# A change to a kernel

A Trainium2 kernel in Tile. Each change is traced through the code before it is run; then its result is given, and at the end why.

## The inputs

From the reference program:

~~~python
kernel_name = 'mk_prb_d1_jaxref_r4_6372e9'
_drawn_inputs = setup_inputs
def setup_inputs(seed: int=0):
    np.random.seed(seed)
    _w = jnp.asarray
    def _L0_attn_setup():
        import jax, jax.numpy as jnp
        import numpy as np
        EMBED_DIM = 256
        NUM_HEADS = 16
        HEAD_DIM = EMBED_DIM // NUM_HEADS
        NUM_FEATS = 64
        YAT_EPS = 0.1
        BATCH = 4
        SEQ = 1024
        def _spherical_features(x, projection):
            x_norm = x / (jnp.linalg.norm(x, axis=-1, keepdims=True) + 1e-08)
            proj = jnp.einsum('bhsd,hfd->bhsf', x_norm, projection)
            return jax.nn.relu(proj) + YAT_EPS
        key = jax.random.key(seed)
        ks = jax.random.split(key, 6)
        s = 1.0 / np.sqrt(EMBED_DIM)
        return {'x': jax.random.normal(ks[0], (BATCH, SEQ, EMBED_DIM), jnp.float32), 'Wq': jax.random.normal(ks[1], (EMBED_DIM, EMBED_DIM), jnp.float32) * s, 'bq': jnp.zeros((EMBED_DIM,), jnp.float32), 'Wk': jax.random.normal(ks[2], (EMBED_DIM, EMBED_DIM), jnp.float32) * s, 'bk': jnp.zeros((EMBED_DIM,), jnp.float32), 'Wv': jax.random.normal(ks[3], (EMBED_DIM, EMBED_DIM), jnp.float32) * s, 'bv': jnp.zeros((EMBED_DIM,), jnp.float32), 'Wo': jax.random.normal(ks[4], (EMBED_DIM, EMBED_DIM), jnp.float32) * s, 'bo': jnp.zeros((EMBED_DIM,), jnp.float32), 'projection': jax.random.normal(ks[5], (NUM_HEADS, NUM_FEATS, HEAD_DIM), jnp.float32)}
    _L0_attn_in = _L0_attn_setup()
    def _L0_ffn_setup():
        import jax, jax.numpy as jnp
        import numpy as np
        NUM_EXPERTS = 8
        TOP_K = 2
        CAP_RATIO = 1.25
        INIT_STD = 0.02
        key = jax.random.key(seed)
        k1, k2, k3, k4 = jax.random.split(key, 4)
        B, T, H, F = (4, 512, 256, 1024)
        x = jax.random.normal(k1, (B, T, H), jnp.float32)
        router_w = jax.random.normal(k2, (NUM_EXPERTS, H), jnp.float32) * INIT_STD
        w1 = jax.random.normal(k3, (NUM_EXPERTS, H, F), jnp.float32) * INIT_STD
        w2 = jax.random.normal(k4, (NUM_EXPERTS, F, H), jnp.float32) * INIT_STD
        return {'x': x, 'router_w': router_w, 'w1': w1, 'w2': w2}
    _L0_ffn_in = _L0_ffn_setup()
    _d = {'L0_attn_x': _L0_attn_in['x'], 'L0_attn_Wq': _L0_attn_in['Wq'], 'L0_attn_bq': _L0_attn_in['bq'], 'L0_attn_Wk': _L0_attn_in['Wk'], 'L0_attn_bk': _L0_attn_in['bk'], 'L0_attn_Wv': _L0_attn_in['Wv'], 'L0_attn_bv': _L0_attn_in['bv'], 'L0_attn_Wo': _L0_attn_in['Wo'], 'L0_attn_bo': _L0_attn_in['bo'], 'L0_attn_projection': _L0_attn_in['projection'], 'L0_ffn_router_w': _L0_ffn_in['router_w'], 'L0_ffn_w1': _L0_ffn_in['w1'], 'L0_ffn_w2': _L0_ffn_in['w2']}
    _x0 = _d['L0_attn_x']
    _d['L0_attn_x'] = jax.random.normal(jax.random.fold_in(jax.random.key(seed), 1), (8, 1024, 256), dtype=_x0.dtype)
    del _x0
    return _d
def setup_inputs(seed=0):
    import zlib
    import numpy as np
    out = dict(_drawn_inputs(seed))
    spreads = {'L0_attn_bq': (0.0, 0.8),
     'L0_attn_bk': (0.0, 0.8),
     'L0_attn_bv': (0.0, 0.1),
     'L0_attn_bo': (0.0, 0.1)}
    factors = {'L0_attn_Wq': 5.889, 'L0_attn_Wk': 5.289, 'L0_attn_Wv': 2.89, 'L0_attn_projection': 8.0}
    for name, (base, spread) in spreads.items():
        noise = np.random.default_rng([zlib.crc32(name.encode()), seed]).standard_normal(out[name].shape)
        drawn = base * np.exp(spread * noise) if base else spread * noise
        out[name] = jnp.asarray(drawn.astype(out[name].dtype))
    for name, factor in factors.items():
        out[name] = (out[name] * factor).astype(out[name].dtype)
    return out
~~~

## The kernel

This version passes the check below.

~~~python
from contextlib import ExitStack
import concourse.bass as bass
import concourse.tile as tile
from concourse.ap import dram_disjoint_views
from concourse import mybir
from concourse.engine_type import EngineType
from concourse.masks import make_identity
from concourse._compat import with_exitstack
F32 = mybir.dt.float32
F32R = mybir.dt.float32r
BF16 = mybir.dt.bfloat16
I32 = mybir.dt.int32
AF = mybir.ActivationFunctionType
ALU = mybir.AluOpType
AX = mybir.AxisListType
P = 128
B, S, D = 8, 1024, 256
NTOK = B * S
H, HD, NF = 16, 16, 64
E, FF = 8, 1024
CAP = int(1.25 * NTOK * 2 / E) + 1
TPE = -(-CAP // P)
SLOTS = TPE * P
TPH = 4
HB = NTOK // (TPH * P)
QKV_N = 3 * D + E
RT = 8
DUMP = 4 * P
NV1 = 9
NKP = 3
KACT = True
QDVE = False
NFC = FF // P
T1 = 16
DLY = (0.5, 1.5, 0.5)
OB = 1
SKEW = 2
SYNC = mybir.DependencyInfo(mybir.DependencyClass.Sync, mybir.DependencyReason.DATA)
@with_exitstack
def kernel_body(
    ctx: ExitStack,
    tc: tile.TileContext,
    x: bass.AP,
    xT: bass.AP,
    wf: bass.AP,
    bqk: bass.AP,
    bv: bass.AP,
    Wo: bass.AP,
    bo: bass.AP,
    proj: bass.AP,
    w1: bass.AP,
    w2: bass.AP,
    out: bass.AP,
):
    nc = tc.nc
    dram = ctx.enter_context(tc.tile_pool(name="dram", bufs=1, space=bass.MemoryType.DRAM))
    xn_d = dram.tile([NTOK + DUMP, D], F32, name="xn_d")
    tbl = dram.tile([E * SLOTS, 2], I32, name="tbl")
    const = ctx.enter_context(tc.tile_pool(name="const", bufs=1))
    ident = const.tile([P, P], F32, name="ident")
    make_identity(nc, ident)
    cnt_f = const.tile([P, E], F32, name="cnt_f")
    nc.vector.memset(cnt_f, 0.0)
    def split(dst_hi, dst_lo, src, neg=False, hi_eng=None):
        sc = -1.0 if neg else 1.0
        nc.scalar.mul(dst_hi, src, sc)
        if neg:
            nc.vector.scalar_tensor_tensor(
                dst_lo, src, -1.0, dst_hi.bitcast(F32), ALU.mult, ALU.subtract
            )
        else:
            nc.vector.tensor_tensor(dst_lo, src, dst_hi.bitcast(F32), ALU.subtract)
    psA = ctx.enter_context(tc.tile_pool(name="psA", bufs=2, space=bass.MemoryType.PSUM))
    psB = ctx.enter_context(tc.tile_pool(name="psB", bufs=5, space=bass.MemoryType.PSUM))
    psC = ctx.enter_context(tc.tile_pool(name="psC", bufs=1, space=bass.MemoryType.PSUM))
    nc.scalar.preload_act_table_set("natural_log_exp_and_others")
    tblv = dram_disjoint_views(tbl, 2 * RT)
    outv = dram_disjoint_views(out, 4)
    cstack = ctx.enter_context(ExitStack())
    astack = ctx.enter_context(ExitStack())
    cc = cstack.enter_context(tc.tile_pool(name="cc", bufs=1))
    keep = cstack.enter_context(tc.tile_pool(name="keep", bufs=6))
    ac = astack.enter_context(tc.tile_pool(name="ac", bufs=1, side="right"))
    wk = astack.enter_context(tc.tile_pool(name="wk", bufs=2, side="right"))
    def rsqrt(dst, v, n, tag):
        l = wk.tile([P, n], F32, tag=tag + "l", name="rs_l")
        nc.scalar.activation(l, v, AF.Ln)
        r = wk.tile([P, n], F32, tag=tag + "r", name="rs_r")
        nc.scalar.activation(r, l, AF.Exp, scale=-0.5)
        t = wk.tile([P, n], F32, tag=tag + "t", name="rs_t")
        nc.vector.tensor_tensor(t, r, r, ALU.mult)
        nc.vector.scalar_tensor_tensor(t, t, -0.5, v, ALU.mult, ALU.mult)
        nc.vector.scalar_tensor_tensor(dst, t, 1.5, r, ALU.add, ALU.mult)
    lns = {}
    def tiles(ap, hb):
        return ap[hb * TPH * P : (hb + 1) * TPH * P, :].rearrange("(t p) d -> p t d", p=P)
    def stage_l(hb):
        xt = wk.tile([P, TPH, D], F32, tag="xt", name="xt", bufs=3)
        nc.sync.dma_start(xt, tiles(x, hb))
        st = wk.tile([P, TPH, 6], F32, tag="st", name="st")
        mv = wk.tile([P, TPH, 2], F32, tag="mv", name="mv")
        for t in range(TPH):
            nc.vector.bn_stats(st[:, t, :], xt[:, t, :])
            nc.vector.bn_aggr(mv[:, t, :], st[:, t, :])
        ve = wk.tile([P, TPH], F32, tag="ve", name="ve")
        nc.vector.tensor_scalar(ve, mv[:, :, 1], 1e-5, None, ALU.add)
        rstd = keep.tile([P, TPH], F32, tag="rstd", name="rstd")
        rsqrt(rstd, ve, TPH, "ln")
        nmr = keep.tile([P, TPH], F32, tag="nmean", name="nmean")
        nc.vector.scalar_tensor_tensor(nmr, mv[:, :, 0], -1.0, rstd, ALU.mult, ALU.mult)
        lns[hb] = rstd, nmr
        yield 0.5
        for t in range(TPH):
            nc.scalar.activation(
                xt[:, t, :], xt[:, t, :], AF.Identity, bias=nmr[:, t : t + 1], scale=rstd[:, t : t + 1]
            )
        nc.sync.dma_start(tiles(xn_d, hb), xt)
        yield 0.5
    whi = ac.tile([P, 2, QKV_N], F32R, name="whi")
    wlo = ac.tile([P, 2, QKV_N], F32R, name="wlo")
    bbc = ac.tile([P, 2 * D], F32, name="bbc")
    ufull = ac.tile([P, P], BF16, name="ufull")
    ustr = ac.tile([P, P], BF16, name="ustr")
    wexp = ac.tile([P, RT, E], F32, name="wexp")
    v1s = [ac.tile([P, H, 32], F32, name=f"v1_{i}") for i in range(NV1)]
    kps = [ac.tile([P, H, NF + 1], F32, name=f"kp_{i}") for i in range(NKP)]
    wohi = cc.tile([P, 2, D], F32R, name="wohi")
    wolo = cc.tile([P, 2, D], F32R, name="wolo")
    bobc = cc.tile([P, D], F32, name="bobc")
    phi = cc.tile([P, 4, D], F32R, name="phi")
    plo = cc.tile([P, 4, D], F32R, name="plo")
    c01 = cc.tile([P, 1], F32, name="c01")
    nums = [cc.tile([P, 8, 32], F32, name=f"num_{i}") for i in range(2)]
    dens = [cc.tile([P, 8, 32], F32, name=f"den_{i}") for i in range(2)]
    qts = {}
    kvp = {}
    nds = {}
    lgs = {}
    ents = {}
    qks = {}
    def rows(hb, tp):
        xw = wk.tile([P, 2, 2 * P], F32, tag="xw", name="xw", bufs=2)
        xhi = wk.tile([P, 2, 2 * P], F32R, tag="xhi", name="xhi", bufs=3)
        xlo = wk.tile([P, 2, 2 * P], F32R, tag="xlo", name="xlo", bufs=2)
        r0 = (hb * TPH + 2 * tp) * P
        nc.sync.dma_start(xw, xT[:, r0 : r0 + 2 * P].rearrange("(k p) n -> p k n", p=P))
        split(xhi, xlo, xw)
        xts[hb, tp] = xhi, xlo
    xts = {}
    def stage_a(hb):
        if hb == 0:
            rows(0, 0)
        b, hh = divmod(hb, 2)
        rstd = lns[hb][0]
        qk = wk.tile([P, TPH, 2 * D], F32, tag="qk", name="qk", bufs=3)
        if hh == 0:
            lgs[b] = wk.tile([P, RT, E], F32, tag="lg", name="lg")
        lg = lgs[b]
        ss = wk.tile([P, TPH, 2 * H], F32, tag="ss", name="ss")
        for tp in range(TPH // 2):
            xhi, xlo = xts.pop((hb, tp))
            for i in range(2):
                if i == 1 and tp == 0:
                    rows(hb, 1)
                    yield 0.4
                if i == 0 and tp == 1 and hb + 1 < HB:
                    rows(hb + 1, 0)
                    yield 0.4
                t = 2 * tp + i
                pqk = psB.tile([P, 512], F32, tag="mm", name="pqk")
                pv = psB.tile([P, 512], F32, tag="mm", name="pv")
                n = 0
                for k in range(2):
                    for a, w in ((xhi, whi), (xhi, wlo), (xlo, whi)):
                        c = slice(i * P, (i + 1) * P)
                        nc.tensor.matmul(pqk, a[:, k, c], w[:, k, 0:512], start=n == 0, stop=n == 5)
                        nc.tensor.matmul(pv[:, : D + E], a[:, k, c], w[:, k, 512:], start=n == 0, stop=n == 5)
                        n += 1
                    yield 1.0
                r = rstd[:, t : t + 1]
                nc.vector.scalar_tensor_tensor(qk[:, t, :], pqk, r, bbc, ALU.mult, ALU.add)
                v1 = v1s[(hb * TPH + t) % NV1]
                nc.scalar.mul(v1[:, :, 0:HD], pv[:, :D].rearrange("p (h d) -> p h d", d=HD), r)
                nc.scalar.mul(lg[:, hh * TPH + t, :], pv[:, D : D + E], r)
                sq = wk.tile([P, 512], F32, tag="sq", name="sq")
                nc.scalar.activation(sq, qk[:, t, :], AF.Square)
                nc.vector.tensor_reduce(
                    ss[:, t, :], sq.rearrange("p (h d) -> p h d", d=HD), axis=AX.X, op=ALU.add
                )
        sv = ss.rearrange("p t h -> p (t h)")
        nc.vector.tensor_scalar(sv, sv, 1e-30, None, ALU.max)
        rs = wk.tile([P, TPH * 2 * H], F32, tag="rs", name="rs")
        rsqrt(rs, sv, TPH * 2 * H, "nm")
        rn = wk.tile([P, TPH, 2 * H], F32, tag="rn", name="rn")
        nv = rn.rearrange("p t h -> p (t h)")
        nc.scalar.activation(nv, rs, AF.Ln, scale=1e-8, bias=1.0)
        nc.scalar.activation(nv, nv, AF.Exp, scale=-1.0)
        nc.gpsimd.tensor_tensor(nv, nv, rs, ALU.mult)
        for g in (slice(H, 2 * H), slice(0, H)):
            for t in range(TPH):
                q3 = qk[:, t, :].rearrange("p (h d) -> p h d", d=HD)[:, g, :]
                nc.gpsimd.tensor_tensor(q3, q3, rn[:, t, g].unsqueeze(2).to_broadcast([P, H, HD]), ALU.mult)
        qks[hb] = qk
    with tc.tile_pool(name="ini", bufs=1) as ini:
        wst = ini.tile([P, 2, QKV_N], F32, name="wst")
        for k in range(2):
            nc.sync.dma_start(wst[:, k, :], wf[k * P : (k + 1) * P, :])
        one = ini.tile([P, P], F32, name="one")
        nc.vector.memset(one, 1.0 / D)
        rows(0, 0)
        l0 = stage_l(0)
        next(l0)
        for v1 in v1s:
            nc.gpsimd.memset(v1, 0.0)
            nc.gpsimd.memset(v1[:, :, 16:17], 1.0)
        for kp in kps:
            nc.gpsimd.memset(kp[:, :, NF : NF + 1], 1.0)
        for c in (slice(0, 512), slice(512, QKV_N)):
            n = c.stop - c.start
            pm = psB.tile([P, 512], F32, tag="mm", name="pm")
            for k in range(2):
                nc.tensor.matmul(pm[:, :n], one, wst[:, k, c], start=k == 0, stop=k == 1)
            for k in range(2):
                nc.vector.tensor_tensor(wst[:, k, c], wst[:, k, c], pm[:, :n], ALU.subtract)
                split(whi[:, k, c], wlo[:, k, c], wst[:, k, c])
        nc.sync.dma_start(bbc, bqk.partition_broadcast(P))
        for _ in l0:
            pass
        for _ in stage_l(1):
            pass
        for _ in stage_a(0):
            pass
        prs = ini.tile([P, 4, D], F32, name="prs")
        nc.sync.dma_start(prs, proj)
        split(phi, plo, prs)
        wost = ini.tile([P, 2, D], F32, name="wost")
        nc.sync.dma_start(wost, Wo.rearrange("(k p) n -> p k n", p=P))
        nc.sync.dma_start(bobc, bo.partition_broadcast(P))
        bvc = ini.tile([P, 2], F32, name="bvc")
        nc.sync.dma_start(bvc, bv.rearrange("(k p) -> p k", p=P), allow_slow_non_contiguous=True)
        nc.vector.memset(c01, 0.1)
        for i in range(2):
            nc.gpsimd.memset(nums[i], 0.0)
            nc.gpsimd.memset(dens[i], 0.0)
        nc.vector.memset(ufull, 1.0)
        nc.gpsimd.memset(ustr, 0.0)
        nc.gpsimd.affine_select(
            ustr, ustr, pattern=[[-1, P]], compare_op=ALU.is_ge, fill=1.0, base=0, channel_multiplier=1
        )
        wexp_i = ini.tile([P, RT, E], I32, name="wexp_i")
        nc.gpsimd.iota(wexp_i, pattern=[[0, RT], [-1, E]], base=E, channel_multiplier=0)
        nc.vector.tensor_copy(wexp, wexp_i)
        tinit = ini.tile([P, E, TPE, 2], I32, name="tinit")
        nc.gpsimd.memset(tinit, 0)
        for t in range(TPE):
            nc.gpsimd.iota(
                tinit[:, :, t, 0], pattern=[[0, E]], base=NTOK + t % 4 * P, channel_multiplier=1
            )
        nc.sync.dma_start(tbl.rearrange("(e p t) c -> p e t c", e=E, p=P), tinit)
        zrow = ini.tile([P, 4, D], F32, name="zrow")
        nc.gpsimd.memset(zrow, 0.0)
        for a in (xn_d, out):
            nc.sync.dma_start(a[NTOK : NTOK + DUMP, :].rearrange("(t p) d -> p t d", p=P), zrow)
        split(wohi, wolo, wost, neg=True)
        bvf = ini.tile([P, 2, P], F32, name="bvf")
        nc.vector.tensor_copy(bvf, bvc.unsqueeze(2).to_broadcast([P, 2, P]))
        pbv = psB.tile([P, 512], F32, tag="mm", name="pbv")
        for k in range(2):
            nc.tensor.matmul(pbv[:, :D], bvf[:, k, :], wost[:, k, :], start=k == 0, stop=k == 1)
        nc.vector.tensor_tensor(bobc, bobc, pbv[:, :D], ALU.add)
    wc = cstack.enter_context(tc.tile_pool(name="wc", bufs=2, reuse_waits="tile"))
    def stage_r(b):
        lg = lgs.pop(b)
        tok0 = b * RT * P
        N3 = [P, RT, E]
        def w3(name):
            return wk.tile(N3, F32, tag="r_" + name, name="r_" + name)
        def w2t(name):
            return wk.tile([P, RT], F32, tag="r_" + name, name="r_" + name)
        def bc(a):
            return a.unsqueeze(2).to_broadcast(N3)
        def pick(l, m, name):
            nc.vector.tensor_reduce(m, l, axis=AX.X, op=ALU.max)
            s = w3("s" + name)
            nc.vector.tensor_tensor(s, l, bc(m), ALU.is_equal)
            nc.vector.tensor_tensor(s, s, wexp, ALU.mult)
            iw = w2t("iw" + name)
            nc.vector.tensor_reduce(iw, s, axis=AX.X, op=ALU.max)
            oh = w3("oh" + name)
            nc.vector.tensor_tensor(oh, s, bc(iw), ALU.is_equal)
            return iw, oh
        m1, m2 = w2t("m1"), w2t("m2")
        iw1, oh1 = pick(lg, m1, "1")
        yield 1
        l2 = w3("l2")
        nc.vector.scalar_tensor_tensor(l2, oh1, -3.0e38, lg, ALU.mult, ALU.add)
        iw2, oh2 = pick(l2, m2, "2")
        yield 1
        ex = w3("ex")
        nc.vector.tensor_tensor(ex, lg, bc(m1), ALU.subtract)
        nc.scalar.activation(ex, ex, AF.Exp)
        se = w2t("se")
        nc.vector.tensor_reduce(se, ex, axis=AX.X, op=ALU.add)
        nc.vector.reciprocal(se, se)
        nc.vector.tensor_tensor(ex, ex, bc(se), ALU.mult)
        pr = wk.tile([P, 2, RT], F32, tag="r_pr", name="r_pr")
        tmp = w3("tmp")
        for i, oh in enumerate((oh1, oh2)):
            nc.vector.tensor_tensor(tmp, ex, oh, ALU.mult)
            nc.vector.tensor_reduce(pr[:, i, :], tmp, axis=AX.X, op=ALU.add)
        dn = w2t("dn")
        nc.vector.tensor_tensor(dn, pr[:, 0, :], pr[:, 1, :], ALU.add)
        nc.vector.reciprocal(dn, dn)
        ent = wk.tile([P, RT, 2, 2], I32, tag="r_ent", name="r_ent")
        nc.gpsimd.iota(ent[:, :, :, 0], pattern=[[P, RT], [0, 2]], base=tok0, channel_multiplier=1)
        for i in range(2):
            nc.vector.tensor_tensor(ent[:, :, i, 1].bitcast(F32), pr[:, i, :], dn, ALU.mult)
        yield 1
        am = wk.tile(N3, BF16, tag="r_am", name="r_am")
        nc.vector.tensor_tensor(am, oh1, oh2, ALU.add)
        pp = psA.tile([P, 512], F32, tag="tr", name="pp")
        W = (RT + 1) * E
        nc.tensor.matmul(pp[:, : RT * E], ustr, am.rearrange("p t e -> p (t e)"), start=True, stop=False, skip_group_check=True)
        for t in range(RT):
            n = RT - t
            nc.tensor.matmul(
                pp[:, (t + 1) * E : W].rearrange("p (n e) -> p n e", e=E),
                ufull,
                am[:, t : t + 1, :].to_broadcast([P, n, E]),
                start=False,
                stop=t == RT - 1,
                skip_group_check=True,
            )
        yield 1
        rk = w3("rk")
        nc.vector.tensor_tensor(
            rk,
            pp[:, : RT * E].rearrange("p (t e) -> p t e", e=E),
            cnt_f.unsqueeze(1).to_broadcast(N3),
            ALU.add,
        )
        nc.vector.tensor_tensor(cnt_f, cnt_f, pp[:, RT * E : W], ALU.add)
        rr = wk.tile([P, 2, RT], F32, tag="r_rr", name="r_rr")
        for i, oh in enumerate((oh1, oh2)):
            nc.vector.tensor_tensor(tmp, rk, oh, ALU.mult)
            nc.vector.tensor_reduce(rr[:, i, :], tmp, axis=AX.X, op=ALU.add)
        yield 1
        ri = wk.tile([P, 2, RT], I32, tag="r_ri", name="r_ri")
        nc.vector.tensor_copy(ri, rr)
        lo = wk.tile([P, 2, RT], I32, tag="r_lo", name="r_lo")
        nc.vector.tensor_scalar(lo, ri, P - 1, None, ALU.bitwise_and)
        nc.vector.tensor_scalar(ri, ri, 7, None, ALU.logical_shift_right)
        ad = wk.tile([P, 2, RT], F32, tag="r_ad", name="r_ad")
        nc.vector.scalar_tensor_tensor(ad, lo, float(TPE), ri, ALU.mult, ALU.add)
        for i, iw in enumerate((iw1, iw2)):
            nc.vector.scalar_tensor_tensor(ad[:, i, :], iw, -float(SLOTS), ad[:, i, :], ALU.mult, ALU.add)
        nc.vector.tensor_scalar(rr, rr, float(CAP), 65536.0, ALU.is_ge, ALU.mult)
        adr = wk.tile([P, 2, RT], I32, tag="r_adr", name="r_adr")
        nc.vector.scalar_tensor_tensor(adr, ad, float(E * SLOTS), rr, ALU.add, ALU.add)
        yield 1
        ents[b] = adr, ent
    def stage_t(b):
        adr, ent = ents.pop(b)
        for t in range(RT):
            for i in range(2):
                yield 0.5
                nc.gpsimd.indirect_dma_start(
                    tblv[2 * t + i][:, :],
                    bass.IndirectOffsetOnAxis(ap=adr[:, i, t : t + 1], axis=0),
                    ent[:, t, i, :],
                    None,
                    bounds_check=E * SLOTS - 1,
                    oob_is_err=False,
                )
                yield 0.5
    def stage_b(hb):
        b, hh = divmod(hb, 2)
        qk = qks.pop(hb)
        if hh == 0:
            kvp[b] = psC.tile([P, 4, NF + 1], F32, tag="kv", name="kv")
        kts = []
        qts[hb] = []
        def stacks(c):
            pt = psA.tile([P, TPH, P], F32, tag="tr", name="pqkt")
            for t in range(TPH):
                nc.tensor.transpose(pt[:, t, :], qk[:, t, c * P : (c + 1) * P], ident)
            for i in range(2):
                if c < 2:
                    s = wc.tile([P, TPH, P], F32R, tag="qt", name="qt", bufs=12)
                    qts[hb].append(s)
                else:
                    s = wk.tile([P, TPH, P], F32R, tag="kt", name="kt", bufs=5)
                    kts.append(s)
                hi, lo = slice(64 * i, 64 * i + 64), slice(64 - 64 * i, 128 - 64 * i)
                nc.scalar.copy(s[hi], pt[hi])
                nc.vector.tensor_tensor(s[lo], pt[hi], s[hi].bitcast(F32), ALU.subtract)
        def kv(t):
            v1 = v1s[(hb * TPH + t) % NV1]
            kp = kps[(hb * TPH + t) % NKP]
            tt = hh * TPH + t
            for g in range(4):
                for j in range(4):
                    h = 2 * (4 * (g // 2) + j) + g % 2
                    nc.tensor.matmul(
                        kvp[b][32 * j : 32 * j + 32, g, :],
                        v1[:, h, :],
                        kp[:, h, :],
                        start=tt == 0 and g == 0,
                        stop=tt == 7 and g == 3,
                        skip_group_check=True,
                    )
        stacks(2)
        yield 0.43
        stacks(3)
        yield 0.43 + DLY[2]
        for t in range(TPH):
            kp = kps[(hb * TPH + t) % NKP]
            for s2 in range(2):
                pf = psB.tile([P, 2, D], F32, tag="mm", name="pf")
                for i in range(2):
                    s = 2 * s2 + i
                    nc.tensor.matmul(pf[:, i, :], kts[s][:, t, :], phi[:, s, :], start=True, stop=False)
                    nc.tensor.matmul(pf[:, i, :], kts[s][:, t, :], plo[:, s, :], start=False, stop=True)
                dst = kp[:, 8 * s2 : 8 * s2 + 8, 0:NF]
                src = pf.rearrange("p i (h f) -> p (i h) f", f=NF)
                if s2 == 0 or KACT:
                    nc.scalar.activation(dst, src, AF.Relu)
                else:
                    nc.vector.tensor_scalar(dst, src, 0.0, None, ALU.max)
                yield 0.43
            if t > 0:
                kv(t - 1)
                yield 1.03
            if t in (0, 2):
                stacks(t // 2)
                yield 0.43
        kv(TPH - 1)
        if hh == 1:
            nds[b] = kv_done(b)
        yield 1.03
    def kv_done(b):
        num, den = nums[b % 2], dens[b % 2]
        kvc = wc.tile([P, 4], F32, tag="kvc", name="kvc")
        nc.vector.tensor_scalar(kvc, kvp[b][:, :, NF], 0.1, None, ALU.mult)
        kvs = wc.tile([P, 4, NF], F32, tag="kvs", name="kvs")
        nc.vector.tensor_tensor(kvs, kvp[b][:, :, 0:NF], kvc.unsqueeze(2).to_broadcast([P, 4, NF]), ALU.add)
        pt = psA.tile([P, 2, 4, 32], F32, tag="tr", name="ptk")
        for g in range(2):
            nc.tensor.transpose(
                pt[:, g].rearrange("p j m -> p (j m)"),
                kvs[:, 2 * g : 2 * g + 2, :].rearrange("p g f -> p (g f)"),
                ident,
            )
        for gg in range(2):
            r = slice(64 * gg, 64 * gg + 64)
            c = slice(16 * gg, 16 * gg + 16)
            for g in range(2):
                nc.vector.tensor_copy(num[r, 4 * g : 4 * g + 4, c], pt[r, g, :, 0:16])
                nc.vector.tensor_copy(
                    den[r, 4 * g : 4 * g + 4, c], pt[r, g, :, 16:17].to_broadcast([64, 4, 16])
                )
        return num, den
    def constants(b):
        num, den = nds[b]
        pc = psA.tile([P, 512], F32, tag="tr", name="pc")
        for p in range(8):
            j, c = p % 4, p // 4
            for i, m in enumerate((num, den)):
                nc.tensor.matmul(
                    pc[32 * j : 32 * j + 32, 2 * c + i : 2 * c + i + 1], m[:, p, :], c01, start=True, stop=True
                )
        cb = wc.tile([P, 4], F32, tag="cb", name="cb")
        nc.vector.tensor_copy(cb, pc[:, :4])
        nds[b] = num, den, cb
    def stage_c(hb):
        b, hh = divmod(hb, 2)
        num, den = nds[b][:2]
        xt = wc.tile([P, TPH, D], F32, tag="xs", name="xs")
        nc.sync.dma_start(xt, tiles(x, hb))
        rstd, nmr = lns.pop(hb)
        sc = wc.tile([P, TPH], F32, tag="sc", name="sc")
        nc.gpsimd.tensor_scalar(sc, rstd, 1.0, None, ALU.add)
        for t in range(TPH):
            nc.scalar.activation(
                xt[:, t, :], xt[:, t, :], AF.Identity, bias=nmr[:, t : t + 1], scale=sc[:, t : t + 1]
            )
        nc.gpsimd.tensor_tensor(xt, xt, bobc.unsqueeze(1).to_broadcast([P, TPH, D]), ALU.add)
        ohi = wc.tile([P, 2, 512], F32R, tag="ohi", name="ohi", bufs=1)
        olo = wc.tile([P, 2, 512], F32R, tag="olo", name="olo", bufs=1)
        for c in range(2):
            qps = []
            for j in range(4):
                p = 4 * c + j
                pf = psB.tile([P, 512], F32, tag="mm", name="pfq")
                s, q = divmod(p, 2)
                rhs = qts[hb][s].rearrange("p t n -> p (t n)")
                nc.tensor.matmul(pf, phi[:, s, q * P : (q + 1) * P], rhs, start=True, stop=False)
                nc.tensor.matmul(pf, plo[:, s, q * P : (q + 1) * P], rhs, start=False, stop=True)
                qp = wc.tile([P, 512], F32, tag="qp", name="qp", bufs=6)
                if j == 3 and QDVE:
                    nc.vector.tensor_scalar(qp, pf, 0.0, None, ALU.max)
                else:
                    nc.scalar.activation(qp, pf, AF.Relu)
                qps.append(qp)
                yield 0.43
                if hh == 0 and c == 0 and j == 1:
                    constants(b)
            if c == 0:
                cb = nds[b][2]
            yield DLY[0]
            pn = psB.tile([P, 512], F32, tag="mm", name="pn")
            pd = psB.tile([P, 512], F32, tag="mm", name="pd")
            for pso, m in ((pd, den), (pn, num)):
                for j in range(4):
                    nc.tensor.matmul(
                        pso[32 * j : 32 * j + 32, :], m[:, 4 * c + j, :], qps[j], start=True, stop=True
                    )
                yield 1.02
            dbias = cb[:, 2 * c + 1 : 2 * c + 2]
            rd = wc.tile([P, 512], F32, tag="rd", name="rd")
            nc.scalar.activation(rd, pd, AF.Ln, bias=dbias)
            nc.scalar.activation(rd, rd, AF.Exp, scale=-1.0)
            dd = wc.tile([P, 512], F32, tag="dd", name="dd")
            nc.vector.scalar_tensor_tensor(dd, pd, dbias, rd, ALU.add, ALU.mult)
            nc.vector.scalar_tensor_tensor(dd, dd, -2.0, rd, ALU.add, ALU.mult)
            nc.vector.scalar_tensor_tensor(dd, pn, cb[:, 2 * c : 2 * c + 1], dd, ALU.add, ALU.mult)
            split(ohi[:, c, :], olo[:, c, :], dd)
        qts.pop(hb)
        yield DLY[1]
        for tp in range(2):
            po = psB.tile([P, 2, D], F32, tag="mm", name="po")
            for i in range(2):
                t = 2 * tp + i
                n = 0
                for c in range(2):
                    for a, w in ((ohi, wohi), (ohi, wolo), (olo, wohi)):
                        nc.tensor.matmul(
                            po[:, i, :], a[:, c, t * P : (t + 1) * P], w[:, c, :], start=n == 0, stop=n == 5
                        )
                        n += 1
            ot = wc.tile([P, 2, D], F32, tag="ot", name="ot")
            nc.vector.tensor_tensor(ot, po, xt[:, 2 * tp : 2 * tp + 2, :], ALU.add)
            r0 = (hb * TPH + 2 * tp) * P
            nc.sync.dma_start(out[r0 : r0 + 2 * P, :].rearrange("(t p) d -> p t d", p=P), ot)
            yield 1.3
    COST = {"l": 1, "r": 6.1, "t": 16, "a": 8.8, "b": 9.4 + DLY[2], "c": 10.1 + DLY[0] * 2 + DLY[1]}
    def interleave(gens):
        live = [[0.0, COST[k], g] for k, g in gens]
        while live:
            live.sort(key=lambda z: z[0] / z[1])
            z = live[0]
            try:
                z[0] += next(z[2]) + 1e-3
            except StopIteration:
                live.pop(0)
    for i in range(-1, HB):
        gens = []
        if 2 <= i + 3 < HB:
            gens.append(("l", stage_l(i + 3)))
        if 0 <= i - 2:
            gens.append(("c", stage_c(i - 2)))
        if 0 <= i < HB:
            gens.append(("b", stage_b(i)))
        if 0 <= i + 2 < HB:
            gens.append(("a", stage_a(i + 2)))
        if 0 <= i and i % 2 == 0 and i < HB:
            gens.append(("r", stage_r(i // 2)))
        if i % 2 == 1 and i > 0:
            gens.append(("t", stage_t(i // 2)))
        interleave(gens)
    astack.close()
    def attention_end():
        for i in (HB - 2, HB - 1):
            for _ in stage_c(i):
                pass
        cstack.close()
    moe(ctx, tc, ident, xn_d, tbl, cnt_f, w1, w2, out, outv, split, psA, psB, psC, attention_end)
def moe(ctx, tc, ident, xn_d, tbl, cnt_f, w1, w2, out, outv, split, ps1, ps2, pstr, attention_end):
    nc = tc.nc
    mw = ctx.enter_context(tc.tile_pool(name="mw", bufs=2, side="right", reuse_waits="tile"))
    mk = ctx.enter_context(tc.tile_pool(name="mk", bufs=2, side="right", reuse_waits="tile"))
    m2 = []
    def load_weights(e):
        w1h = mw.tile([P, 2, FF], F32R, tag="w1h", name="w1h")
        w1l = mw.tile([P, 2, FF], F32R, tag="w1l", name="w1l")
        w2h = mw.tile([P, NFC, D], F32R, tag="w2h", name="w2h")
        w2l = mw.tile([P, NFC, D], F32R, tag="w2l", name="w2l")
        sl = mk.tile([P, TPE, 2], I32, tag="sl", name="sl", bufs=3)
        nc.sync.dma_start(sl, tbl[e * SLOTS : (e + 1) * SLOTS, :].rearrange("(p t) c -> p t c", p=P))
        def part(i):
            k, j = i % 4 // 2, i % 2
            st = mw.tile([P, 512], F32, tag="wst", name="wst", bufs=3)
            if i < 4:
                c = slice(512 * j, 512 * j + 512)
                nc.sync.dma_start(st, w1[e, k * P : (k + 1) * P, c])
                split(w1h[:, k, c], w1l[:, k, c], st)
            else:
                q = 2 * (2 * k + j)
                s3 = st.rearrange("p (c n) -> p c n", n=D)
                nc.sync.dma_start(s3, w2[e, q * P : (q + 2) * P, :].rearrange("(c p) n -> p c n", p=P))
                split(w2h[:, q : q + 2, :], w2l[:, q : q + 2, :], s3)
        return (w1h, w1l, w2h, w2l, sl), part
    def gather(sl, t0, nt):
        xg = mk.tile([P, 4, D], F32, tag="xg", name="xg", bufs=3)
        for t in range(nt):
            nc.gpsimd.indirect_dma_start(
                xg[:, t, :], None, xn_d[:, :], bass.IndirectOffsetOnAxis(ap=sl[:, t0 + t, 0:1], axis=0)
            )
        return xg
    def to_rows(xg, nt, k, x2=None):
        N = nt * P
        if x2 is None:
            xh = mk.tile([P, 2, 512], F32R, tag="xh", name="xh")
            xl = mk.tile([P, 2, 512], F32R, tag="xl", name="xl")
            x2 = xh, xl
        pt = pstr.tile([P, 512], F32, tag="kv", name="pt")
        for t in range(nt):
            nc.tensor.transpose(pt[:, t * P : (t + 1) * P], xg[:, t, k * P : (k + 1) * P], ident)
        split(x2[0][:, k, :N], x2[1][:, k, :N], pt[:, :N])
        return x2
    def layer1(wts, x2, N, f):
        w1h, w1l = wts[0], wts[1]
        xh, xl = x2
        ph = ps1.tile([P, 512], F32, tag="tr", name="ph")
        n = 0
        for k in range(2):
            for w, a in ((w1h, xh), (w1l, xh), (w1h, xl)):
                nc.tensor.matmul(ph[:, :N], w[:, k, f * P : (f + 1) * P], a[:, k, :N], start=n == 0, stop=n == 5)
                n += 1
        return ph
    def act(ph, N, tag="", bufs=4):
        h = mk.tile([P, 512], F32, tag="h", name="h", bufs=3)
        nc.scalar.activation(h[:, :N], ph[:, :N], AF.Silu)
        hh = (m2[0] if tag else mk).tile([P, 512], F32R, tag="hh" + tag, name="hh", bufs=bufs)
        hl = (m2[0] if tag else mk).tile([P, 512], F32R, tag="hl" + tag, name="hl", bufs=bufs)
        nc.vector.tensor_copy(hh[:, :N], h[:, :N])
        nc.vector.tensor_tensor(hl[:, :N], h[:, :N], hh[:, :N].bitcast(F32), ALU.subtract)
        return hh, hl
    def layer2(wts, py, h2, nt, f):
        w2h, w2l = wts[2], wts[3]
        hh, hl = h2
        for t in range(nt):
            c = slice(t * P, (t + 1) * P)
            o = py[t // 2][:, t % 2, :]
            first = f == 0 and t % 2 == 0
            last = f == NFC - 1 and (t % 2 == 1 or t == nt - 1)
            nc.tensor.matmul(o, hh[:, c], w2h[:, f, :], start=first, stop=False, skip_group_check=True)
            nc.tensor.matmul(o, hh[:, c], w2l[:, f, :], start=False, stop=False, skip_group_check=True)
            nc.tensor.matmul(o, hl[:, c], w2h[:, f, :], start=False, stop=last, skip_group_check=True)
    group = []
    def combine(sl, py, t0, nt, views=True):
        yo = m2[0].tile([P, 4, D], F32, tag="yo", name="yo")
        for t in range(nt):
            nc.vector.tensor_scalar(
                yo[:, t, :], py[t // 2][:, t % 2, :], sl[:, t0 + t, 1:2].bitcast(F32), None, ALU.mult
            )
        new = []
        for t in range(nt):
            ins = nc.gpsimd.indirect_dma_start(
                (outv[t] if views else out)[:, :],
                bass.IndirectOffsetOnAxis(ap=sl[:, t0 + t, 0:1], axis=0),
                yo[:, t, :],
                None,
                compute_op=ALU.add,
            )
            for old in group if views else ():
                tc.add_manual_dep(ins.ins, old.ins.name, SYNC, reason="rows of another expert")
            new.append(ins)
        group[:] = new
    def new_py(nt):
        return [ps2.tile([P, 2, D], F32, tag="mm", name="py") for i in range((nt + 1) // 2)]
    def weights_now(e):
        w, part = load_weights(e)
        for i in range(8):
            part(i)
        return w
    def over_rows(e):
        xg = gather(W[e][4], T1, 2)
        pt = pstr.tile([P, 2, 2 * P], F32, tag="kv", name="pto")
        for k in range(2):
            for t in range(2):
                nc.tensor.transpose(pt[:, k, t * P : (t + 1) * P], xg[:, t, k * P : (k + 1) * P], ident)
        xh = m2[0].tile([P, 2, 2 * P], F32R, tag="xoh", name="xoh", bufs=1)
        xl = m2[0].tile([P, 2, 2 * P], F32R, tag="xol", name="xol", bufs=1)
        split(xh, xl, pt)
        return xh, xl
    def over1(e, x2, i):
        xh, xl = x2
        w1h, w1l = W[e][0], W[e][1]
        phs = [ps1.tile([P, 2, 2 * P], F32, tag="tr", name="pho") for _ in range(OB)]
        for arm in tc.Switch({EngineType.PE: any_over[e]}, n=2):
            if arm == 0:
                for ph in phs:
                    nc.tensor.matmul(ph.rearrange("p j n -> p (j n)"), zb[:, :P], zb, start=True, stop=True)
            else:
                for b in range(OB):
                    for j in range(2):
                        f = 2 * (OB * i + b) + j
                        n = 0
                        for k in range(2):
                            for w, a in ((w1h, xh), (w1l, xh), (w1h, xl)):
                                nc.tensor.matmul(
                                    phs[b][:, j, :],
                                    w[:, k, f * P : (f + 1) * P],
                                    a[:, k, :],
                                    start=n == 0,
                                    stop=n == 5,
                                )
                                n += 1
        return [act(ph.rearrange("p j n -> p (j n)"), 512, "o", 4) for ph in phs]
    def over2(e, h2s):
        w2h, w2l = W[e][2], W[e][3]
        py = ps2.tile([P, 2, D], F32, tag="mm", name="pyo")
        for arm in tc.Switch({EngineType.PE: n_over[e]}, n=3):
            if arm < 2:
                nc.tensor.matmul(
                    py.rearrange("p t d -> p (t d)"), zb[:, :P], zb, start=True, stop=arm == 0, skip_group_check=True
                )
            for f in range(NFC if arm else 0):
                hh, hl = h2s[f // 2]
                for t in range(arm):
                    c = slice((f % 2 * 2 + t) * P, (f % 2 * 2 + t + 1) * P)
                    for n, (a, w) in enumerate(((hh, w2h), (hh, w2l), (hl, w2h))):
                        nc.tensor.matmul(
                            py[:, t, :],
                            a[:, c],
                            w[:, f, :],
                            start=arm == 2 and f == 0 and t == 0 and n == 0,
                            stop=f == NFC - 1 and t == arm - 1 and n == 2,
                            skip_group_check=True,
                        )
        combine(W[e][4], [py], T1, 2)
    W = {0: weights_now(0)}
    blocks = [(e, t0) for e in range(E) for t0 in range(0, T1, 4)]
    XG, X = {}, {}
    def prefetch(n):
        if n < len(blocks):
            e, t0 = blocks[n]
            XG[n] = gather(W[e][4], t0, 4)
    prefetch(0)
    prefetch(1)
    attention_end()
    m2.append(ctx.enter_context(tc.tile_pool(name="mk2", bufs=2, reuse_waits="tile")))
    X[0] = to_rows(XG[0], 4, 0)
    to_rows(XG[0], 4, 1, X[0])
    cnt_i = mk.tile([1, 2 * E + 1], I32, name="cnt_i", bufs=1)
    over = mk.tile([1, 3, E], F32, name="over", bufs=1)
    for i, lim in enumerate((T1 * P, (T1 + 1) * P)):
        nc.vector.tensor_scalar(over[:, i, :], cnt_f[0:1, :], float(lim), None, ALU.is_gt)
    nc.vector.tensor_tensor(over[:, 1, :], over[:, 0, :], over[:, 1, :], ALU.add)
    nc.vector.tensor_reduce(over[:, 2, 0:1], cnt_f[0:1, :], axis=AX.X, op=ALU.max)
    nc.vector.tensor_copy(cnt_i, over.rearrange("p a e -> p (a e)")[:, : 2 * E + 1])
    zb = mk.tile([P, 512], BF16, name="zb", bufs=1)
    nc.vector.memset(zb, 0.0)
    any_over, n_over = [], []
    for e in range(E):
        any_over.append(nc.tensor.value_load(cnt_i[0:1, e : e + 1], min_val=0, max_val=1))
        n_over.append(nc.tensor.value_load(cnt_i[0:1, E + e : E + e + 1], min_val=0, max_val=2))
    hs, pys = {}, {}
    def finish(v):
        n, f = divmod(v, NFC)
        e, t0 = blocks[n]
        if f == 0:
            pys[n] = new_py(4)
        layer2(W[e], pys[n], hs.pop(v), 4, f)
        if f == NFC - 1:
            combine(W[e][4], pys.pop(n), t0, 4)
    ho, xo = {}, {}
    for n, (e, t0) in enumerate(blocks):
        first, last = t0 == 0, t0 == T1 - 4
        if first and e + 1 < E:
            W[e + 1], part = load_weights(e + 1)
            todo = [(part, i) for i in range(8)]
        for f in range(NFC):
            u = n * NFC + f
            if f == 1:
                prefetch(n + 2)
            if last and f == 2:
                xo[e] = over_rows(e)
            if n + 1 < len(blocks):
                if f == 3:
                    X[n + 1] = to_rows(XG[n + 1], 4, 0)
                if f == 5:
                    to_rows(XG[n + 1], 4, 1, X[n + 1])
            if f % 2 == 0 and todo:
                p, i = todo.pop(0)
                p(i)
            hs[u] = act(layer1(W[e], X[n], 4 * P, f), 4 * P)
            if u >= SKEW:
                finish(u - SKEW)
            if first and e > 0 and f < 4 // OB:
                ho.setdefault(e - 1, []).extend(over1(e - 1, xo[e - 1], f))
            if first and e > 0 and f == 4 // OB + 1:
                over2(e - 1, ho.pop(e - 1))
    n = len(blocks) * NFC
    for v in range(n - SKEW, n):
        finish(v)
    for i in range(4 // OB):
        ho.setdefault(E - 1, []).extend(over1(E - 1, xo[E - 1], i))
    over2(E - 1, ho.pop(E - 1))
    most = nc.values_load(cnt_i[0:1, 2 * E : 2 * E + 1], min_val=0, max_val=NTOK)
    with tc.If(most > (T1 + 2) * P):
        nt = TPE - T1 - 2
        for e in range(E):
            w = weights_now(e)
            xg = gather(w[4], T1 + 2, nt)
            x2 = to_rows(xg, nt, 0)
            to_rows(xg, nt, 1, x2)
            py = new_py(nt)
            for f in range(NFC):
                layer2(w, py, act(layer1(w, x2, nt * P, f), nt * P), nt, f)
            combine(w[4], py, T1 + 2, nt, views=False)
def _layout(i):
    import numpy as _np
    x = _np.asarray(i["L0_attn_x"]).reshape(NTOK, D)
    pt = _np.asarray(i["L0_attn_projection"]).transpose(0, 2, 1)
    proj = _np.zeros((2, 4, HD, 4, 4, NF), pt.dtype)
    for h in range(H):
        proj[:, h % 4, :, h // 4, h % 4, :] = pt[h]
    return {
        "x": x,
        "xT": x.T,
        "wf": _np.concatenate(
            [_np.asarray(i["L0_attn_" + n]) for n in ("Wq", "Wk", "Wv")] + [_np.asarray(i["L0_ffn_router_w"]).T], axis=1
        ),
        "bqk": _np.concatenate([_np.asarray(i["L0_attn_bq"]), _np.asarray(i["L0_attn_bk"])]),
        "bv": i["L0_attn_bv"],
        "Wo": i["L0_attn_Wo"],
        "bo": i["L0_attn_bo"],
        "proj": proj.reshape(P, 4, D),
        "w1": i["L0_ffn_w1"],
        "w2": i["L0_ffn_w2"],
    }
_OUTS = [((NTOK + DUMP, D), "float32")]
def kernel(**inputs):
    import numpy as _np
    import concourse.bacc as _bacc
    import concourse.tile as _tile
    from concourse import mybir as _mybir
    from concourse.bass_utils import run_bass_kernel_spmd as _run
    nc = _bacc.Bacc("TRN2", target_bir_lowering=False, num_devices=1)
    arrays, args = {}, []
    for name, a in _layout(inputs).items():
        a = _np.ascontiguousarray(a)
        arrays[f"in_{name}_dram"] = a
        args.append(nc.dram_tensor(f"in_{name}_dram", a.shape, _mybir.dt.from_np(a.dtype), kind="ExternalInput").ap())
    for i, (shape, dtype) in enumerate(_OUTS):
        dt = _mybir.dt.from_np(_np.dtype(dtype))
        args.append(nc.dram_tensor(f"out_{i}_dram", shape, dt, kind="ExternalOutput").ap())
    with _tile.TileContext(nc) as tc:
        kernel_body(tc, *args)
    r = _run(nc, [arrays], core_ids=[0])
    return r.results[0]["out_0_dram"][:NTOK].reshape(B, S, D)
~~~

## The check

Each version is built for the chip and then run in the instruction-level simulator with its race detector on. The run must end, and the outputs must be finite and agree with the reference within bounds. A version can fail by a data race, a semaphore race, a deadlock, NaN or inf, wrong values, a read of memory that it has not written, or a refusal by the build. The simulator fills memory that was never written with NaN and refuses most reads of bytes that still belong to an earlier tile. Tile gives a tile its slot at its first write; tiles of one tag take their slots in the order in which the code first writes them, while other ready work may be reordered; a deadlock over slots is found when the kernel is built.

## Change 1, to the kernel above

~~~diff
--- before.py
+++ after.py
@@ -35,6 +35,8 @@
 DLY = (0.5, 1.5, 0.5)
 OB = 1
 SKEW = 2
+NPH = 1
+END = (5,10)
 SYNC = mybir.DependencyInfo(mybir.DependencyClass.Sync, mybir.DependencyReason.DATA)
 @with_exitstack
 def kernel_body(
@@ -444,7 +446,8 @@
         nc.vector.tensor_scalar(kvc, kvp[b][:, :, NF], 0.1, None, ALU.mult)
         kvs = wc.tile([P, 4, NF], F32, tag="kvs", name="kvs")
         nc.vector.tensor_tensor(kvs, kvp[b][:, :, 0:NF], kvc.unsqueeze(2).to_broadcast([P, 4, NF]), ALU.add)
-        pt = psA.tile([P, 2, 4, 32], F32, tag="tr", name="ptk")
+        pool, tag = (psB, "mm") if b == B - 1 else (psA, "tr")
+        pt = pool.tile([P, 2, 4, 32], F32, tag=tag, name="ptk")
         for g in range(2):
             nc.tensor.transpose(
                 pt[:, g].rearrange("p j m -> p (j m)"),
@@ -462,7 +465,8 @@
         return num, den
     def constants(b):
         num, den = nds[b]
-        pc = psA.tile([P, 512], F32, tag="tr", name="pc")
+        pool, tag = (psB, "mm") if b == B - 1 else (psA, "tr")
+        pc = pool.tile([P, 512], F32, tag=tag, name="pc")
         for p in range(8):
             j, c = p % 4, p // 4
             for i, m in enumerate((num, den)):
@@ -569,10 +573,13 @@
             gens.append(("t", stage_t(i // 2)))
         interleave(gens)
     astack.close()
-    def attention_end():
-        for i in (HB - 2, HB - 1):
-            for _ in stage_c(i):
-                pass
+    def delayed(by, gen):
+        yield by
+        yield from gen
+    def attention_end(gen):
+        COST["d"] = COST["c"] + END[0]
+        COST["m"] = END[1] + 6
+        interleave([("c", stage_c(HB - 2)), ("d", delayed(END[0], stage_c(HB - 1))), ("m", delayed(END[1], gen))])
         cstack.close()
     moe(ctx, tc, ident, xn_d, tbl, cnt_f, w1, w2, out, outv, split, psA, psB, psC, attention_end)
 def moe(ctx, tc, ident, xn_d, tbl, cnt_f, w1, w2, out, outv, split, ps1, ps2, pstr, attention_end):
@@ -739,10 +746,16 @@
             XG[n] = gather(W[e][4], t0, 4)
     prefetch(0)
     prefetch(1)
-    attention_end()
+    def begin():
+        for k in range(2):
+            X[0] = to_rows(XG[0], 4, k, X.get(0))
+            yield 1
+        for f in range(NPH):
+            PH[f] = layer1(W[0], X[0], 4 * P, f)
+            yield 2
+    PH = {}
+    attention_end(begin())
     m2.append(ctx.enter_context(tc.tile_pool(name="mk2", bufs=2, reuse_waits="tile")))
-    X[0] = to_rows(XG[0], 4, 0)
-    to_rows(XG[0], 4, 1, X[0])
     cnt_i = mk.tile([1, 2 * E + 1], I32, name="cnt_i", bufs=1)
     over = mk.tile([1, 3, E], F32, name="over", bufs=1)
     for i, lim in enumerate((T1 * P, (T1 + 1) * P)):
@@ -785,7 +798,7 @@
             if f % 2 == 0 and todo:
                 p, i = todo.pop(0)
                 p(i)
-            hs[u] = act(layer1(W[e], X[n], 4 * P, f), 4 * P)
+            hs[u] = act(PH.pop(u) if u in PH else layer1(W[e], X[n], 4 * P, f), 4 * P)
             if u >= SKEW:
                 finish(u - SKEW)
             if first and e > 0 and f < 4 // OB:
~~~

### Trace

1. Hunks in order.
 - Constants `NPH = 1` and `END = (5,10)`.
 - `kv_done`: for `b == 7`, `ptk` moves from psA tag `tr` (2 banks) to psB tag `mm` (5 banks).
 - `constants`: `pc` moves in the same way for `b == 7`.
 - `attention_end(gen)`: `stage_c(14)`, `stage_c(15)` delayed by 5, and a generator delayed by 10 go through `interleave`. Before, 14 ran whole and then 15. Tags touched include `xs`, `sc`, `cb`, `ohi`, `olo`, `qp`, `rd`, `dd`, `ot`, `mm`.
 - `begin()` holds the two `to_rows` calls on block 0 (psC tag `kv`) and one `layer1` (psA tag `tr`), kept in `PH`.
 - The main loop takes `PH.pop(u)` for u = 0.

2. `ptk` is `[P, 2, 4, 32]` F32, 1 KiB per partition, and `pc` is 2 KiB; both fit one bank of `mm`. TensorE writes them and VectorE reads them through `tensor_copy`, as before. Could a column of `pc` be read unwritten? For p = 0..7, j is 0..3 and c is 0..1, so columns 0..3 are written on all four 32-row bands, and `pc[:, :4]` reads just those. No fault here.

3. `begin()`: on the first trip `X.get(0)` is None, so `to_rows` makes `xh, xl` and returns them; the second trip reuses them for k = 1. Then `layer1(W[0], X[0], 512, 0)` reads both halves, each already written. `PH[0]` has n = 0 and f = 0, which matches u = 0; for u = 1 the `in PH` test is false. Is `W[0]` known before? `W = {0: weights_now(0)}` and `prefetch(0)` precede the call. `xg` goes through `to_rows` once per k. Names and data are sound.

4. `PH[0]` holds one `tr` bank until `act` at u = 0. In the tail, do other users of `tr` need both banks? `ptk` and `pc` of b = 7 now use `mm`, and `stage_c` uses only `mm`. One `tr` bank is left for the next `ph`, and `act` for u = 0 is written before it. No cycle on `tr`.

5. Now `interleave` with two `stage_c`. COST: c = 10.1 + 1.0 + 1.5 = 12.6; d = 17.6; m = 16. The generator with the smallest z/COST moves next. Cumulative yields inside `stage_c`, leaving out the 1e-3 per step:
 - c = 0: four times 0.43 gives 1.72, DLY[0] gives 2.22, two times 1.02 gives 4.26. The next resume emits rd, dd and `split(ohi[:, 0, :], ...)`.
 - c = 1: 5.98, 6.48, 8.52. The next resume emits the split for c = 1.
 - DLY[1]: 10.02. The next resume emits the first `po` group, 11.32; the next resume emits the second `po`, 12.62.

6. As fractions, for hb 14 (z / 12.6) and hb 15 ((z + 5) / 17.6):
 - split c = 0: 14 at 0.338, 15 at 0.526.
 - split c = 1: 14 at 0.676, 15 at 0.768.
 - first `po`: 14 at 0.795, 15 at 15.02 / 17.6 = 0.853.
 - second `po`: 14 at 11.32 / 12.6 = 0.898, 15 at 16.32 / 17.6 = 0.927.
 The 1e-3 terms, about 15 to 17 of them, shift these by about 0.001, so the order is firm. The emitted order of the last groups is po14a, po15a, po14b, po15b.

7. Question: with `ohi` and `olo` at `bufs=1`, does 15's split at 0.526 stop everything? The slot belongs to 14's tile, first written at 0.338 and read until po14b. So the first write of 15's `ohi`, `nc.scalar.mul(dst_hi, src, sc)`, must wait for all accessors of 14's `ohi`, the po14b matmuls among them, because they read `a[:, c, t * P : (t + 1) * P]` for t = 2, 3. That alone only postpones it: 14's remaining work is on other tiles and may be reordered ahead.

8. Does 14 reach its split c = 1 meanwhile? `dd` has 2 slots, in order 14c0, 15c0, 14c1, 15c1. 15c0's dd is held by the blocked split. 14c0's slot frees after its own split, 14c1 takes it, is split and frees it, and 15c1 takes that. `rd` frees after the last-but-one `scalar_tensor_tensor` of its half, which needs no `ohi`. The `mm` banks pd and pn free on the dd operations, again without `ohi`. So 14's `ohi` gets both halves, and 15's pd and pn do not hold banks for ever. `xs` has 2 slots, one for each hb. No cycle up to here.

9. `qp` has 6 slots. 15c0 and 14c1 emit their four each between 0.284 and 0.475, interleaved. Each qp is freed by its own j matmuls into pd and pn; the matmul for j needs only `qps[j]`, so slots can return one by one. This does not close a cycle by itself on the lines seen.

10. Now the `po` tiles. All four are `psB.tile([P, 2, D], F32, tag="mm", name="po")`. Tiles of one tag are first written in code order, so po14b, third in order, may have its first write only after po15a has had its first write. po15a's first write is the matmul with `a` = 15's `ohi[:, 0, 0:128]`.
 - po15a first matmul needs 15's `ohi` written.
 - 15's `ohi` write needs the single `ohi` slot, thus the release of 14's `ohi`.
 - That release needs the po14b matmuls.
 - po14b's first matmul follows po15a's first matmul in the order of tag `mm`.
 This is a closed cycle.

11. Can the five `mm` banks open it? Free banks do not alter the order of first writes within the tag, so spare banks are no help. Could po14b be treated as ready work to reorder? It is a first write of tag `mm`, and that order is kept; only other work may move. The old `attention_end` emitted po14a and po14b before any of `stage_c(15)`, so there the release came first. In the main loop each pass has a single "c" generator, so two such stages never overlapped.

12. The cycle is over slots, so it is met when the kernel is built, before any data could race or be read wrong. Remaining places: `cstack.close()` still follows the `interleave`, and `m2` still opens after it. The moved PSUM tiles and the early `layer1` closed in steps 2 to 4.

13. Weighing: one fault, fixed by the emission order and not by timing: the single `ohi` slot against the `mm` order of po15a and po14b. Nothing else found ranks above it. The forecast is a deadlock over slots found when the kernel is built.

Verdict before the run: it deadlocks (chance of passing: 6 in 100).

### Result

The version deadlocked.

~~~text
DeadlockException: Deadlock detected!
Tile sl_10722 (needed by I-10723, InstDMACopy from kernel.py::596) is waiting for a slot of tag 'sl' (without tag= or offset=, a tile's tag is its name) of pool 'mk' (bufs=3); all of that tag's slots are held by sl_8002, sl_8509, sl_9507.
Tile ohi_8131 (needed by I-8205, InstActivation from kernel.py::68) is waiting for a slot of tag 'ohi' (without tag= or offset=, a tile's tag is its name) of pool 'wc' (bufs=1); all of that tag's slots are held by ohi_8071.
Tile w1h_9503 (needed by I-9511, InstActivation from kernel.py::68) is waiting for a slot of tag 'w1h' (without tag= or offset=, a tile's tag is its name) of pool 'mw' (bufs=2); all of that tag's slots are held by w1h_7998, w1h_8505.
Tile hh_8625 (needed by I-8627, InstTensorCopy from kernel.py::643) is waiting for a slot of tag 'hh' (without tag= or offset=, a tile's tag is its name) of pool 'mk' (bufs=4); all of that tag's slots are held by hh_8517, hh_8543, hh_8560, hh_8596.
Tile wst_9888 (needed by I-9889, InstDMACopy from kernel.py::602) is waiting for a slot of tag 'wst' (without tag= or offset=, a tile's tag is its name) of pool 'mw' (bufs=3); all of that tag's slots are held by wst_9509, wst_9635, wst_9742.
Tile h_8709 (needed by I-8710, InstActivation from kernel.py::640) is waiting for a slot of tag 'h' (without tag= or offset=, a tile's tag is its name) of pool 'mk' (bufs=3); all of that tag's slots are held by h_8623, h_8655, h_8684.
Tile ph_8769 (needed by I-8770, InstMatmult from kernel.py::635) is waiting for a slot of tag 'tr' of pool 'psA' (bufs=2); all of that tag's slots are held by ph_8702, ph_8731.
Tile pt_9157 (needed by I-9158, InstMatmult from kernel.py::625) is waiting for a slot of tag 'kv' of pool 'psC' (bufs=1); all of that tag's slots are held by pt_9100.
[cut]
~~~

## Trying a fix

Step 10 found this fault. The message's ohi_8131, wanted by I-8205 from the `split` line 68, is the ohi of hb 15; ohi_8071, holding the one slot (bufs=1), is that of hb 14. The sl, w1h, hh and ph lines likely wait behind it. The message is cut.

~~~diff
--- before.py
+++ after.py
@@ -490,6 +490,12 @@
             )
         nc.gpsimd.tensor_tensor(xt, xt, bobc.unsqueeze(1).to_broadcast([P, TPH, D]), ALU.add)
-        ohi = wc.tile([P, 2, 512], F32R, tag="ohi", name="ohi", bufs=1)
-        olo = wc.tile([P, 2, 512], F32R, tag="olo", name="olo", bufs=1)
+        if hb == HB - 1:
+            ohs = [wc.tile([P, 512], F32R, tag="qt", name="ohq", bufs=12) for _ in range(2)]
+            ols = [wc.tile([P, 512], F32R, tag="qt", name="olq", bufs=12) for _ in range(2)]
+        else:
+            ohi = wc.tile([P, 2, 512], F32R, tag="ohi", name="ohi", bufs=1)
+            olo = wc.tile([P, 2, 512], F32R, tag="olo", name="olo", bufs=1)
+            ohs = [ohi[:, k, :] for k in range(2)]
+            ols = [olo[:, k, :] for k in range(2)]
         for c in range(2):
             qps = []
@@ -529,5 +535,5 @@
             nc.vector.scalar_tensor_tensor(dd, dd, -2.0, rd, ALU.add, ALU.mult)
             nc.vector.scalar_tensor_tensor(dd, pn, cb[:, 2 * c : 2 * c + 1], dd, ALU.add, ALU.mult)
-            split(ohi[:, c, :], olo[:, c, :], dd)
+            split(ohs[c], ols[c], dd)
         qts.pop(hb)
         yield DLY[1]
@@ -538,7 +544,7 @@
                 n = 0
                 for c in range(2):
-                    for a, w in ((ohi, wohi), (ohi, wolo), (olo, wohi)):
+                    for a, w in ((ohs, wohi), (ohs, wolo), (ols, wohi)):
                         nc.tensor.matmul(
-                            po[:, i, :], a[:, c, t * P : (t + 1) * P], w[:, c, :], start=n == 0, stop=n == 5
+                            po[:, i, :], a[c][:, t * P : (t + 1) * P], w[:, c, :], start=n == 0, stop=n == 5
                         )
                         n += 1
~~~

Tag `qt` has 12 slots; after `stage_c(13)` only hb 14 and 15 hold four each, so the four 2 KiB halves of hb 15 fit without waiting for hb 14 or adding space. Doubling `ohi` and `olo` would add 8 KiB to roughly 206 of 208. The interleaving stays. In `qp`, 14c1's third tile waits on pn15c0, but the tiles up to it need four of five `mm` banks. A miscount there is the main risk, with one hidden behind the cut message. Chance of passing: 85 in 100.

The patched version passed the check.

The run confirms that separate tiles for hb 15 cure the deadlock while `END = (5,10)` and the interleaving stay; it was checked in the simulator and not run on a chip. `olo` was mended together with `ohi`, and no run tested either alone. The price is that four more tiles share tag `qt`, whose spare slots depend on `stage_c(13)` being over. The forecast's "roughly 206 of 208" is an estimate that no run tested.

## Why change 1 failed

The check's rule decides the case: tiles of one tag are first written in code order. The second `po` of hb 14 therefore follows the first `po` of hb 15 in tag `mm`, and that one reads an `ohi` for which the single slot is not free until the matmuls that write the second `po` of hb 14 have read hb 14's `ohi`. Before the change, `for i in (HB - 2, HB - 1)` ran one stage whole before the next, and that protected the slot.

On a chip. The build stops while the instructions are being ordered, so no program exists and nothing reaches a chip.

The trace in hindsight. The forecast was right, and by the cause that the runs support. Steps 6, 7 and 10 decided it, and they hold.

The first run confirmed the blocked `ohi` slot and the failure at build time of step 12, without printing the `mm` edge. The patched version passed with the moved `ptk` and `pc` and the early `layer1` in place, so steps 2 to 4 agree with it.

To carry over. When two stages that used to run one after the other are interleaved, check every tag that has fewer slots than the tiles the stages together hold at once, `bufs=1` being the plainest case. Then list the first writes of any tag they share in emitted order, and see whether any use of the held tile stands behind a write that needs the held slot.
